# A change to a kernel

A Trainium2 kernel in raw Bass. Each change is traced through the code before it is run; then its result is given, and at the end why.

## The inputs

From the reference program:

~~~python
kernel_name = 'mk_perceiver_d1_seqx_r4_3a2d67'
~~~

The reference program's inputs, by name, type and shape:

~~~text
x: float32 [64, 64, 256]
ctx_1024: float32 [64, 256, 256]
L0_xattn_Wq: float32 [256, 256]
L0_xattn_bq: float32 [256]
L0_xattn_Wk: float32 [256, 256]
L0_xattn_bk: float32 [256]
L0_xattn_Wv: float32 [256, 256]
L0_xattn_bv: float32 [256]
L0_xattn_Wo: float32 [256, 256]
L0_xattn_bo: float32 [256]
L0_attn_w_qkv: float32 [256, 768]
L0_attn_b_qkv: float32 [768]
L0_attn_w_out: float32 [256, 256]
L0_attn_b_out: float32 [256]
L0_ffn_w_gate: float32 [1024, 256]
L0_ffn_w_up: float32 [1024, 256]
L0_ffn_w_down: float32 [256, 1024]
~~~

## The kernel

This version passes the check below. Parts that the changes do not touch are left out, as marked.

~~~python
import concourse.bass as bass
from concourse import mybir
from contextlib import ExitStack
F32 = mybir.dt.float32
BF16 = mybir.dt.bfloat16
ALU = mybir.AluOpType
ACT = mybir.ActivationFunctionType
AX = mybir.AxisListType
P = 128
L = 64
S = 256
D = 256
H = 16
E = D // H
KT = D // P
PAIRS = H // 2
INNER = 1024
IT = INNER // P
EPS = 1e-5
ROUND = 12582912.0
def block_kernel(nc, x, ctx_t, wq, bq, wk, bk, wv, bv, wo, bo, w_qkv, b_qk, b_v2, w_out, b_out,
                 w_gate, w_up, w_down, ident, q_mask, q_mask8, o_mask, i_mask, causal, out):
    B = x.shape[0]
    NT = B * L // P
    x_v = x.rearrange("(t b) l d -> t (b l) d", b=2)
# ... lines 26 to 28 left out
    with ctx:
        def sb(name, shape, dt=F32):
            return ctx.enter_context(nc.sbuf_tensor(name, shape, dt))
        def sem(name):
            return ctx.enter_context(nc.semaphore(name))
        bank = [ctx.enter_context(nc.psum_tensor(f"bank{i}", [P, 512], F32)) for i in range(8)]
        id_sb = sb("id_sb", [P, P])
        qm_sb = sb("qm_sb", [P, 4])
        qm8_sb = sb("qm8_sb", [P, 8])
        om_sb = sb("om_sb", [P, 2])
        im_sb = sb("im_sb", [P, 2])
        ca_sb = sb("ca_sb", [P, L])
        minus_half = sb("minus_half", [P, 1])
        wq_sb = sb("wq_sb", [P, KT, D])
        wk_sb = sb("wk_sb", [P, KT, D])
        wv_sb = sb("wv_sb", [P, KT, D])
        wo_sb = sb("wo_sb", [P, KT, D])
        bq_sb = sb("bq_sb", [P, KT])
        bk_sb = sb("bk_sb", [P, KT])
        bv_sb = sb("bv_sb", [P, D])
# ... lines 49 to 59 left out
        xn = sb("xn", [P, D])
        x_sb = sb("x_sb", [P, D])
        c_sb = [sb(f"c_sb{s}", [P, KT, S]) for s in range(2)]
        xnT = sb("xnT", [P, KT, P])
        qT = sb("qT", [P, KT, P])
        qbd = [sb(f"qbd{s}", [P, KT, 4, L]) for s in range(2)]
        kT = sb("kT", [P, KT, S])
        v_sb = [sb(f"v_sb{s}", [P, 2, D]) for s in range(2)]
        nmax = sb("nmax", [P, PAIRS])
        rsum = sb("rsum", [P, PAIRS])
        rinv = sb("rinv", [P, PAIRS])
        probs = sb("probs", [P, PAIRS, S])
        probsT = sb("probsT", [P, PAIRS, 2, P])
        o_half = sb("o_half", [P, KT, L])
        oT = sb("oT", [P, KT, P])
        qkT = [sb(f"qkT{s}", [P, 2 * KT, P]) for s in range(2)]
        qbd8 = [sb(f"qbd8{s}", [P, KT, 8, P]) for s in range(2)]
# ... lines 77 to 112 left out
        const_set = sem("const_set")
        def on_all(b):
            return b.rearrange("(a n) -> a n", a=1).to_broadcast([P, D])
        k_of = lambda w: w.rearrange("(k p) o -> p k o", p=P)
        SET1 = [(wq_sb[:], k_of(wq)), (bq_sb[:], bq), (id_sb[:], ident),
                (wk_sb[:], k_of(wk)), (bk_sb[:], bk), (qm_sb[:], q_mask),
                (wv_sb[:], k_of(wv)), (bv_sb[:], on_all(bv)), (om_sb[:], o_mask),
                (wo_sb[:], k_of(wo)), (bo_sb[:], on_all(bo))]
        SET2 = [(wqkv_sb[:], k_of(w_qkv)), (bqk_sb[:], b_qk),
                (bv2_sb[:], on_all(b_v2)), (wout_sb[:], k_of(w_out)),
# ... lines 123 to 128 left out
        c_in = [sem(f"c_in{s}") for s in range(2)]
# ... lines 130 to 134 left out
        xt_ev = sem("xt_ev")
        q_mm = sem("q_mm")
        q_ev = sem("q_ev")
        qbd_done = sem("qbd_done")
        k_mm = sem("k_mm")
        k_ev = sem("k_ev")
        v_mm = sem("v_mm")
        v_ev = sem("v_ev")
        s_mm = sem("s_mm")
        max_done = sem("max_done")
        exp_done = sem("exp_done")
        inv_done = sem("inv_done")
        norm_done = sem("norm_done")
        t_mm = sem("t_mm")
        pt_dve = sem("pt_dve")
        pt_act = sem("pt_act")
        pv_mm = sem("pv_mm")
        oh_done = sem("oh_done")
        o_ev = sem("o_ev")
        y_mm = sem("y_mm")
        y_ev = sem("y_ev")
        kp, vp, op, mp = bank[0], bank[1], bank[2], bank[3]
        sp = bank[4:8]
        k_ps = kp[:].rearrange("p (m s) -> p m s", m=KT)
        v_ps = vp[:].rearrange("p (m s) -> p m s", m=2)
        o_ps = op[:, 0:KT * P].rearrange("p (m h q) -> p m h q", m=KT, h=2)
        xt_ps = mp[:, 0:D].rearrange("p (k t) -> p k t", k=KT)
        q_ps = mp[:, D:2 * D].rearrange("p (m t) -> p m t", m=KT)
        y_ps = mp[:, 0:D]
        y2_ps = bank[7][:, 0:D]
        rows = lambda g: slice(64 * (g % 2), 64 * (g % 2) + 64)
# ... lines 166 to 172 left out
        def pe_q(pe, t):
            pe.wait_ge(xt_ev, t + 1)
            for m in range(KT):
                for k in range(KT):
                    last = nc.tensor.matmul(q_ps[:, m, :], wq_sb[:, k, m * P:(m + 1) * P],
                                            xnT[:, k, :], start=k == 0, stop=k == KT - 1)
            last.then_inc(q_mm, 1)
        def pe_kv(pe, t, s):
            b = t * 2 + s
            pe.wait_ge(c_in[s], (t + 1) * 16)
            pe.wait_ge(k_ev, b * 2)
            for m in range(KT):
                for k in range(KT):
                    last = nc.tensor.matmul(k_ps[:, m, :], wk_sb[:, k, m * P:(m + 1) * P],
                                            c_sb[s][:, k, :], start=k == 0, stop=k == KT - 1)
            last.then_inc(k_mm, 1)
            pe.wait_ge(v_ev, b)
            for kh in range(2):
                for k in range(KT):
                    last = nc.tensor.matmul(v_ps[:, kh, :], c_sb[s][:, k, kh * P:(kh + 1) * P],
                                            wv_sb[:, k, :], start=k == 0, stop=k == KT - 1)
            last.then_inc(v_mm, 1)
        def pe_scores(pe, t, s):
            b = t * 2 + s
            pe.wait_ge(k_ev, b * 2 + 2)
            pe.wait_ge(qbd_done, b + 1)
            for g in range(4):
                m = g // 2
                for u in range(2):
                    last = nc.tensor.matmul(
                        sp[g][:, u * S:(u + 1) * S],
                        qbd[s][rows(g), m, 2 * u:2 * u + 2, :].rearrange("p a q -> p (a q)"),
                        kT[rows(g), m, :], start=True, stop=True)
                last.then_inc(s_mm, 1)
        def pe_transpose(pe, t, s):
            b = t * 2 + s
            for g in range(4):
                pe.wait_ge(norm_done, b * 4 + g + 1)
                for u in range(2):
                    for kh in range(2):
                        c = (2 * u + kh) * P
                        last = nc.tensor.transpose(sp[g][:, c:c + P],
                                                   probs[:, 2 * g + u, kh * P:(kh + 1) * P], id_sb[:])
                last.then_inc(t_mm, 1)
        def pe_pv(pe, t, s):
            b = t * 2 + s
            pe.wait_ge(v_ev, b + 1)
            pe.wait_ge(o_ev, b)
            for m in range(KT):
                if m == 0:
                    pe.wait_ge(pt_dve, b * 3 + 2)
                else:
                    pe.wait_ge(pt_dve, b * 3 + 3)
                    pe.wait_ge(pt_act, b + 1)
                for kh in range(2):
                    for c in range(4):
                        j = 4 * m + c
                        last = nc.tensor.matmul(op[32 * c:32 * c + 32, m * P:(m + 1) * P],
                                                v_sb[s][:, kh, 32 * j:32 * j + 32],
                                                probsT[:, j, kh, :], start=kh == 0, stop=kh == 1)
            last.then_inc(pv_mm, 1)
        def pe_out(pe, t, last_tile):
            pe.wait_ge(o_ev, t * 2 + 2)
            if not last_tile:
                pe.wait_ge(q_ev, t * 2 + 4)
            for k in range(KT):
                last = nc.tensor.matmul(y_ps, oT[:, k, :], wo_sb[:, k, :],
                                        start=k == 0, stop=k == KT - 1)
            last.then_inc(y_mm, 1)
        def dve_stats(v, t, src, arrived=None):
            if arrived is not None:
                v.wait_ge(arrived[0], arrived[1])
            v.wait_ge(stats_s[0], t * 3)
            v.wait_ge(xn_s[0], t)
            nc.vector.bn_stats(stat[:], src).then_inc(stats_s[0], 1)
            v.drain()
            nc.vector.bn_aggr(mv[:], stat[:]).then_inc(stats_s[0], 1)
            v.wait_ge(stats_s[0], t * 3 + 2)
            v.wait_ge(rstd_s[0], t)
            nc.vector.tensor_scalar(vare[:], mv[:, 1:2], EPS, None, ALU.add).then_inc(stats_s[0], 1)
        stats_s, xn_s, rstd_s = [stats], [xn_done], [rstd_done]
        def dve_xn(v, t, src, free, per_tile=1):
            v.wait_ge(rstd_s[0], t + 1)
            v.wait_ge(free, t * per_tile)
            nc.vector.tensor_scalar(xn[:], src, mv[:, 0:1], rstd[:, 0:1],
                                    ALU.subtract, ALU.mult).then_inc(xn_s[0], 1)
        def dve_v(v, t, s):
            v.wait_ge(v_mm, t * 2 + s + 1)
            nc.vector.tensor_tensor(v_sb[s][:], v_ps, bv_sb[:].unsqueeze(1).to_broadcast([P, 2, D]),
                                    ALU.add).then_inc(v_ev, 1)
        def dve_pt(v, t, s):
            b = t * 2 + s
            for g in range(3):
                v.wait_ge(t_mm, b * 4 + g + 1)
                nc.vector.tensor_copy(probsT[:, 2 * g:2 * g + 2, :, :].rearrange("p a b c -> p (a b c)"),
                                      sp[g][:]).then_inc(pt_dve, 1)
        def dve_o(v, t, s):
            b = t * 2 + s
            v.wait_ge(pv_mm, b + 1)
            v.wait_ge(o_ev, b)
            nc.vector.tensor_scalar(o_half[:], o_ps[:, :, 0, :], om_sb[:, 0:1], None,
                                    ALU.mult).then_inc(oh_done, 1)
            v.wait_ge(oh_done, b + 1)
            nc.vector.scalar_tensor_tensor(oT[:, :, s * L:(s + 1) * L], o_ps[:, :, 1, :],
                                           om_sb[:, 1:2], o_half[:], ALU.mult,
                                           ALU.add).then_inc(o_ev, 1)
        def dve_y(v, t):
            v.wait_ge(y_mm, t + 1)
            v.wait_ge(xb_done, t + 1)
            r = x_all[:, bass.ds(t, 1), :].rearrange("p a d -> p (a d)")
            nc.vector.tensor_tensor(r, y_ps, r, ALU.add).then_inc(y_ev, 1)
        def dve_softmax(v, t, s):
            b = t * 2 + s
            def inverse(g):
                v.wait_ge(exp_done, b * 8 + 2 * g + 2)
                nc.vector.reciprocal(rinv[:, 2 * g:2 * g + 2], rsum[:, 2 * g:2 * g + 2])\
                  .then_inc(inv_done, 1)
            for g in range(4):
                v.wait_ge(s_mm, b * 4 + g + 1)
                nc.vector.tensor_reduce(nmax[:, 2 * g:2 * g + 2],
                                        sp[g][:].rearrange("p (u s) -> p u s", u=2), AX.X, ALU.max,
                                        negate=True).then_inc(max_done, 1)
                if g >= 1:
                    inverse(g - 1)
            inverse(3)
        def act_xt(a, t):
            a.wait_ge(xt_mm, t + 1)
            nc.scalar.activation(xnT[:], xt_ps, ACT.Copy).then_inc(xt_ev, 1)
        def act_q(a, t):
            a.wait_ge(q_mm, t + 1)
            a.wait_ge(qbd_done, t * 2)
            for m in range(KT):
                nc.scalar.activation(qT[:, m, :], q_ps[:, m, :], ACT.Identity,
                                     bias=bq_sb[:, m:m + 1]).then_inc(q_ev, 1)
        def act_k(a, t, s):
            a.wait_ge(k_mm, t * 2 + s + 1)
            for m in range(KT):
                nc.scalar.activation(kT[:, m, :], k_ps[:, m, :], ACT.Identity,
                                     bias=bk_sb[:, m:m + 1]).then_inc(k_ev, 1)
        def act_pt(a, t, s):
            b = t * 2 + s
            a.wait_ge(t_mm, b * 4 + 4)
            nc.scalar.activation(probsT[:, 6:8, :, :].rearrange("p a b c -> p (a b c)"), sp[3][:],
                                 ACT.Copy).then_inc(pt_act, 1)
        def act_exp(a, t, s):
            b = t * 2 + s
            for g in range(4):
                a.wait_ge(max_done, b * 4 + g + 1)
                for u in range(2):
                    j = 2 * g + u
                    nc.scalar.activation(probs[:, j, :], sp[g][:, u * S:(u + 1) * S], ACT.Exp,
                                         bias=nmax[:, j:j + 1],
                                         accum_out=rsum[:, j:j + 1]).then_inc(exp_done, 1)
        def pool_rstd(p, t):
            p.wait_ge(stats_s[0], t * 3 + 3)
            p.wait_ge(xn_s[0], t)
            nc.gpsimd.tensor_tensor(rstd[:], vare[:], minus_half[:], ALU.pow).then_inc(rstd_s[0], 1)
        def pool_xb(p, t):
            p.wait_ge(x_in, (t + 1) * 16)
            nc.gpsimd.tensor_tensor(x_all[:, bass.ds(t, 1), :].rearrange("p a d -> p (a d)"),
                                    x_sb[:], bo_sb[:], ALU.add).then_inc(xb_done, 1)
        def pool_qbd(p, t, s):
            p.wait_ge(q_ev, t * 2 + 2)
            if not isinstance(t, int) or t > 0:
                p.wait_ge(s_mm, t * 8 + 4 * s - 4)
            nc.gpsimd.tensor_tensor(
                qbd[s][:], qT[:, :, s * L:(s + 1) * L].unsqueeze(2).to_broadcast([P, KT, 4, L]),
                qm_sb[:].unsqueeze(1).unsqueeze(3).to_broadcast([P, KT, 4, L]),
                ALU.mult).then_inc(qbd_done, 1)
        def pool_norm(p, t, s):
            b = t * 2 + s
            for g in range(4):
                p.wait_ge(inv_done, b * 4 + g + 1)
                pr = probs[:, 2 * g:2 * g + 2, :]
                nc.gpsimd.tensor_tensor(pr, pr, rinv[:, 2 * g:2 * g + 2].unsqueeze(2)
                                        .to_broadcast([P, 2, S]), ALU.mult).then_inc(norm_done, 1)
        with nc.Block() as block:
            @block.sync
            def _(sp_):
                sp_.dma_start(x_sb[:], x_v[0]).then_inc(x_in, 16)
                sp_.dma_start(c_sb[0][:], c_v[0, 0]).then_inc(c_in[0], 16)
                for dst, src in SET1:
                    sp_.dma_start(dst, src).then_inc(w1_in, 16)
                sp_.dma_start(c_sb[1][:], c_v[0, 1]).then_inc(c_in[1], 16)
                for dst, src in SET2:
                    sp_.dma_start(dst, src).then_inc(w2_in, 16)
                for dst, src in SET3:
                    sp_.dma_start(dst, src).then_inc(w3_in, 16)
                with sp_.Fori(0, NT - 1) as t:
                    sp_.wait_ge(xn_done, t + 1)
                    sp_.wait_ge(xb_done, t + 1)
                    sp_.dma_start(x_sb[:], x_v[bass.ds(t + 1, 1)].rearrange("a p d -> (a p) d"))\
                       .then_inc(x_in, 16)
                    for s in range(2):
                        sp_.wait_ge(v_mm, t * 2 + s + 1)
                        sp_.dma_start(c_sb[s][:], c_v[bass.ds(t + 1, 1), s].rearrange(
                            "a p k s -> (a p) k s")).then_inc(c_in[s], 16)
            @block.tensor
            def _(pe):
                pe.wait_ge(w1_in, 16 * len(SET1))
                pe_xt(pe, 0)
                pe_q(pe, 0)
                pe_kv(pe, 0, 0)
                pe_scores(pe, 0, 0)
                def body(t, last):
                    pe_kv(pe, t, 1)
                    pe_transpose(pe, t, 0)
                    pe_pv(pe, t, 0)
                    if not last:
                        pe_xt(pe, t + 1)
                    pe_scores(pe, t, 1)
                    if not last:
                        pe_q(pe, t + 1)
                        pe_kv(pe, t + 1, 0)
                    pe_transpose(pe, t, 1)
                    pe_pv(pe, t, 1)
                    pe_out(pe, t, last)
                    if not last:
                        pe_scores(pe, t + 1, 0)
                body(0, False)
                with pe.Fori(1, NT - 1) as t:
                    body(t, False)
                body(NT - 1, True)
            @block.vector
            def _(v):
                nc.vector.memset(minus_half[:], -0.5).then_inc(const_set, 1)
                nc.vector.memset(ones[:], 1.0).then_inc(const_set, 1)
                dve_stats(v, 0, x_sb[:], (x_in, 16))
                dve_xn(v, 0, x_sb[:], xt_mm)
                v.wait_ge(w1_in, 16 * len(SET1))
                dve_v(v, 0, 0)
                dve_softmax(v, 0, 0)
                def body(t, last):
                    if not last:
                        dve_stats(v, t + 1, x_sb[:], (x_in, (t + 2) * 16))
                    dve_v(v, t, 1)
                    dve_pt(v, t, 0)
                    dve_o(v, t, 0)
                    if not last:
                        dve_xn(v, t + 1, x_sb[:], xt_mm)
                    dve_softmax(v, t, 1)
                    if not last:
                        dve_v(v, t + 1, 0)
                    dve_pt(v, t, 1)
                    dve_o(v, t, 1)
                    dve_y(v, t)
                    if not last:
                        dve_softmax(v, t + 1, 0)
                body(0, False)
                with v.Fori(1, NT - 1) as t:
                    body(t, False)
                body(NT - 1, True)
            @block.scalar
            def _(a):
                a.wait_ge(w1_in, 16 * len(SET1))
                act_xt(a, 0)
                act_q(a, 0)
                act_k(a, 0, 0)
                act_exp(a, 0, 0)
                def body(t, last):
                    act_k(a, t, 1)
                    act_pt(a, t, 0)
                    if not last:
                        act_xt(a, t + 1)
                    act_exp(a, t, 1)
                    if not last:
                        act_q(a, t + 1)
                        act_k(a, t + 1, 0)
                    act_pt(a, t, 1)
                    if not last:
                        act_exp(a, t + 1, 0)
                body(0, False)
                with a.Fori(1, NT - 1) as t:
                    body(t, False)
                body(NT - 1, True)
            @block.gpsimd
            def _(p):
                p.wait_ge(const_set, 2)
                pool_rstd(p, 0)
                p.wait_ge(w1_in, 16 * len(SET1))
                pool_xb(p, 0)
                pool_qbd(p, 0, 0)
                pool_qbd(p, 0, 1)
                pool_norm(p, 0, 0)
                def body(t, last):
                    if not last:
                        pool_rstd(p, t + 1)
                        pool_xb(p, t + 1)
                    pool_norm(p, t, 1)
                    if not last:
                        pool_qbd(p, t + 1, 0)
                        pool_qbd(p, t + 1, 1)
                        pool_norm(p, t + 1, 0)
                body(0, False)
                with p.Fori(1, NT - 1) as t:
                    body(t, False)
                body(NT - 1, True)
# ... lines 470 to 561 left out
        def dve_softmax2(v, t):
# ... lines 563 to 571 left out
            nc.vector.tensor_tensor(sc[:], sc[:], nmax2[:].unsqueeze(2).to_broadcast([P, 16, L]),
                                    ALU.subtract).then_inc(sub_done, 1)
        def dve_sum2(v, t):
            v.wait_ge(exp2_done, t + 1)
            nc.vector.tensor_reduce(rsum2[:], sc[:], AX.X, ALU.add).then_inc(sum2_done, 1)
            v.wait_ge(sum2_done, t + 1)
            nc.vector.reciprocal(rinv2[:], rsum2[:]).then_inc(inv2_done, 1)
        def dve_o2(v, t):
            v.wait_ge(pv2_mm, t + 1)
            for i in range(2):
                ps = o2_ps[i][:, 0:KT * P].rearrange("p (m h q) -> p m h q", m=KT, h=2)
                v.wait_ge(o2_ev, t * 2 + i)
                nc.vector.tensor_scalar(o_half2[:], ps[:, :, 0, :], om_sb[:, 0:1], None,
                                        ALU.mult).then_inc(oh2_done, 1)
                v.wait_ge(oh2_done, t * 2 + i + 1)
                nc.vector.scalar_tensor_tensor(oT2[:, :, i * L:(i + 1) * L], ps[:, :, 1, :],
                                               om_sb[:, 1:2], o_half2[:], ALU.mult,
                                               ALU.add).then_inc(o2_ev, 1)
        def dve_y2(v, t):
            v.wait_ge(y2_mm, t + 1)
# ... lines 592 to 635 left out
        def pool_xb2(p, t):
            p.wait_ge(xn2_done, t + 1)
            nc.gpsimd.tensor_tensor(at(t), at(t), bout_sb[:], ALU.add).then_inc(xb2_done, 1)
# ... lines 639 to 647 left out
                def body(t, par, ahead2, ahead1):
                    if ahead2:
                        pe_qk(pe, t + 2)
                    pe_transpose2(pe, t)
                    pe_pv2(pe, t, par)
                    if ahead1:
                        pe_scores2(pe, t + 1, 1 - par)
                    if ahead2:
                        pe_v2(pe, t + 2)
                    pe_out2(pe, t)
# ... lines 658 to 674 left out
                def body(t, par, ahead2, ahead1):
                    if ahead2:
                        dve_stats(v, t + 2, at(t + 2))
                        dve_xn(v, t + 2, at(t + 2), xt2_mm)
                        dve_qk(v, t + 2, par)
                    dve_o2(v, t)
                    if ahead1:
                        dve_softmax2(v, t + 1)
                        dve_sum2(v, t + 1)
                    if ahead2:
                        dve_v2(v, t + 2)
                    dve_y2(v, t)
# ... lines 687 to 694 left out
            def _(a):
                a.wait_ge(w2_in, 16 * len(SET2))
                for t in range(2):
                    act_xt2(a, t)
                    act_v2(a, t, t)
                act_exp2(a, 0)
                def body(t, par, ahead2, ahead1):
                    if ahead2:
                        act_xt2(a, t + 2)
                    act_pt2(a, t)
                    if ahead1:
                        act_exp2(a, t + 1)
                    if ahead2:
                        act_v2(a, t + 2, par)
                body(0, 0, True, True)
                body(1, 1, True, True)
                with a.Fori(1, NT // 2 - 1) as n:
                    body(n * 2, 0, True, True)
                    body(n * 2 + 1, 1, True, True)
                body(NT - 2, 0, False, True)
                body(NT - 1, 1, False, False)
            @block.gpsimd
            def _(p):
                p.wait_ge(w2_in, 16 * len(SET2))
                for t in range(2):
                    pool_rstd(p, t)
                    pool_xb2(p, t)
                    pool_qbd8(p, t, t)
                pool_norm2(p, 0)
                def body(t, par, ahead2, ahead1):
                    if ahead2:
                        pool_rstd(p, t + 2)
                        pool_qbd8(p, t + 2, par)
                    if ahead1:
                        pool_norm2(p, t + 1)
                    if ahead2:
                        pool_xb2(p, t + 2)
                body(0, 0, True, True)
                body(1, 1, True, True)
                with p.Fori(1, NT // 2 - 1) as n:
                    body(n * 2, 0, True, True)
                    body(n * 2 + 1, 1, True, True)
                body(NT - 2, 0, False, True)
                body(NT - 1, 1, False, False)
# ... lines 739 to 830 left out
        def round_ht(t, n, eng):
            return nc.vector.tensor_scalar(
                hqT[:, 4 * n:4 * n + 4, :].rearrange("p a b -> p (a b)"), h_ps[n][:],
                ROUND, -ROUND, ALU.add, ALU.add).then_inc(ht_ev, 1)
        def dve_ht(v, t):
            for n in range(2):
# ... lines 837 to 870 left out
        with nc.Block() as block:
            @block.sync
            def _(sp_):
                with sp_.Fori(0, NT // 2) as n:
                    for par in range(2):
                        sp_.wait_ge(fin_done, n * 2 + par + 1)
                        sp_.dma_start(out_v[bass.ds(n * 2 + par, 1)].rearrange("a p d -> (a p) d"),
                                      y_sb[par][:]).then_inc(out_done[par], 16)
                for par in range(2):
                    sp_.wait_ge(out_done[par], 16 * (NT // 2))
            @block.tensor
            def _(pe):
                pe.wait_ge(wabs_done, 3)
                nc.tensor.matmul(ws_ps, ones[:], w_abs[:], start=True, stop=True).then_inc(wsum_mm, 1)
                pe.wait_ge(wq_step, 9)
                pe_gate_up(pe, 0)
                def body(t, ahead):
                    if ahead:
                        pe_gate_up(pe, t + 1)
                    pe_down(pe, t)
                body(0, True)
                with pe.Fori(1, NT - 1) as t:
                    body(t, True)
                body(NT - 1, False)
            @block.vector
            def _(v):
# ... lines 897 to 903 left out
                v.wait_ge(wscale, 1)
                nc.vector.reciprocal(w_scale[:], w_mean[:]).then_inc(wscale, 1)
                v.wait_ge(wscale, 2)
                for i in range(3):
                    nc.vector.tensor_scalar(w_raw[i][:], w_raw[i][:], w_scale[:, i:i + 1], 1.0,
                                            ALU.mult, ALU.min).then_inc(wq_step, 1)
                    v.wait_ge(wq_step, 3 * i + 1)
                    nc.vector.tensor_scalar(w_raw[i][:], w_raw[i][:], -1.0, ROUND,
                                            ALU.max, ALU.add).then_inc(wq_step, 1)
                    v.wait_ge(wq_step, 3 * i + 2)
                    nc.vector.tensor_scalar(wb[i], w_raw[i][:], -ROUND, None,
                                            ALU.add).then_inc(wq_step, 1)
                v.wait_ge(y2_ev, NT)
                dve_stats(v, 0, at(0))
                dve_xn(v, 0, at(0), aq, 7)
                dve_quant_x(v, 0, 0)
                def body(t, par, ahead):
                    if ahead:
                        dve_stats(v, t + 1, at(t + 1))
                        dve_xn(v, t + 1, at(t + 1), aq, 7)
                        dve_quant_x(v, t + 1, 1 - par)
                    dve_hid(v, t, par)
                    dve_hq(v, t)
                    dve_ht(v, t)
                    dve_fin(v, t, par)
# ... lines 929 to 936 left out
            def _(a):
                act_xqt(a, 0)
                def body(t, par, ahead):
                    act_silu(a, t, par)
                    if ahead:
                        act_xqt(a, t + 1)
                    act_scale_h(a, t)
                body(0, 0, True)
                body(1, 1, True)
                with a.Fori(1, NT // 2 - 1) as n:
                    body(n * 2, 0, True)
                    body(n * 2 + 1, 1, True)
                body(NT - 2, 0, True)
                body(NT - 1, 1, False)
            @block.gpsimd
            def _(p):
                pool_rstd(p, 0)
                with p.Fori(1, NT) as t:
                    pool_rstd(p, t)
_NAMES = ["x", "ctx_t", "wq", "bq", "wk", "bk", "wv", "bv", "wo", "bo", "w_qkv", "b_qk", "b_v2", "w_out",
          "b_out", "w_gate", "w_up", "w_down", "ident", "q_mask", "q_mask8", "o_mask", "i_mask",
          "causal"]
def kernel(**inputs):
    import numpy as np
    import concourse.bacc as bacc
# ... lines 962 to 964 left out
    q_mask = (((p // E) % 4)[:, None] == np.arange(4)) * np.float32(E ** -0.5)
    q_mask8 = ((p // E)[:, None] == np.arange(8)) * np.float32(E ** -0.5)
    o_mask = ((p // E) % 2)[:, None] == np.arange(2)
    i_mask = (p // L)[:, None] == np.arange(2)
    big = np.float32(3e38)
    causal = np.where(np.arange(L)[None, :] <= (p % L)[:, None], big, -big)
    per_partition = lambda b: b.reshape(-1, P).T
    laid = [a["x"], a["ctx_1024"].transpose(0, 2, 1), a["L0_xattn_Wq"].T, per_partition(a["L0_xattn_bq"]),
# ... lines 973 to 975 left out
            a["L0_attn_w_out"], a["L0_attn_b_out"], a["L0_ffn_w_gate"].T, a["L0_ffn_w_up"].T,
            a["L0_ffn_w_down"].T, np.eye(P, dtype=np.float32), q_mask.astype(np.float32),
            q_mask8.astype(np.float32), o_mask.astype(np.float32), i_mask.astype(np.float32),
            causal.astype(np.float32)]
    nc = bacc.Bacc("TRN2", target_bir_lowering=False, num_devices=1)
    arrays, args = {}, []
    for name, v in zip(_NAMES, laid):
        v = np.ascontiguousarray(v)
        arrays[f"in_{name}"] = v
        args.append(nc.dram_tensor(f"in_{name}", v.shape, mybir.dt.from_np(v.dtype),
                                   kind="ExternalInput").ap())
    out = nc.dram_tensor("out", a["x"].shape, F32, kind="ExternalOutput").ap()
# ... lines 988 to 991 left out
~~~

## The check

Each version is built for the chip and then run in the instruction-level simulator with its race detector on. The run must end, and the outputs must be finite and agree with the reference within bounds. A version can fail by a data race, a semaphore race, a deadlock, NaN or inf, wrong values, a read of memory that it has not written, or a refusal by the build. The simulator fills memory that was never written with NaN and refuses most reads of bytes that still belong to an earlier tile. The race detector takes semaphore waits and drains, with what follows from them, as order. Queue order serves between TensorE's matmuls and transposes, except in the row-tile case below; on another engine it does not order a compute instruction's write after an earlier compute instruction's read, whatever the distance. It also counts as data races, when nothing orders them, two engines on one PSUM bank and 32-partition quadrant, reads included; two matmuls from different row tiles of one tiling mode into one bank and quadrant; and two Pool instructions in which different Q7 cores both read or both write the same 16 partitions, the cores being counted from each operand's start partition. A wait on an engine's compute instruction covers its earlier compute instructions. Most reads of SBUF or PSUM bytes last written under another tensor's name are refused, padding included.

## Change 1, to the kernel above

~~~diff
--- before.py
+++ after.py
@@ -3,6 +3,7 @@
 from contextlib import ExitStack
 F32 = mybir.dt.float32
 BF16 = mybir.dt.bfloat16
+F32R = mybir.dt.float32r
 ALU = mybir.AluOpType
 ACT = mybir.ActivationFunctionType
 AX = mybir.AxisListType
@@ -19,7 +20,7 @@
 EPS = 1e-5
 ROUND = 12582912.0
 def block_kernel(nc, x, ctx_t, wq, bq, wk, bk, wv, bv, wo, bo, w_qkv, b_qk, b_v2, w_out, b_out,
-                 w_gate, w_up, w_down, ident, q_mask, q_mask8, o_mask, i_mask, causal, out):
+                 w_gate, w_up, w_down, ident, q_mask, q_mask8, o_mask, i_mask, h_mask, causal, out):
     B = x.shape[0]
     NT = B * L // P
     x_v = x.rearrange("(t b) l d -> t (b l) d", b=2)
@@ -37,11 +38,14 @@
         qm8_sb = sb("qm8_sb", [P, 8])
         om_sb = sb("om_sb", [P, 2])
         im_sb = sb("im_sb", [P, 2])
+        hm_sb = sb("hm_sb", [P, 2 * E])
         ca_sb = sb("ca_sb", [P, L])
         minus_half = sb("minus_half", [P, 1])
         wq_sb = sb("wq_sb", [P, KT, D])
         wk_sb = sb("wk_sb", [P, KT, D])
         wv_sb = sb("wv_sb", [P, KT, D])
+        wkh, wkl = sb("wkh", [P, KT, D], F32R), sb("wkl", [P, KT, D], F32R)
+        wvh, wvl = sb("wvh", [P, KT, D], F32R), sb("wvl", [P, KT, D], F32R)
         wo_sb = sb("wo_sb", [P, KT, D])
         bq_sb = sb("bq_sb", [P, KT])
         bk_sb = sb("bk_sb", [P, KT])
@@ -60,17 +64,22 @@
         xn = sb("xn", [P, D])
         x_sb = sb("x_sb", [P, D])
         c_sb = [sb(f"c_sb{s}", [P, KT, S]) for s in range(2)]
+        ch = [sb(f"ch{s}", [P, KT, S], F32R) for s in range(2)]
+        cl = [sb(f"cl{s}", [P, KT, S], F32R) for s in range(2)]
         xnT = sb("xnT", [P, KT, P])
-        qT = sb("qT", [P, KT, P])
-        qbd = [sb(f"qbd{s}", [P, KT, 4, L]) for s in range(2)]
-        kT = sb("kT", [P, KT, S])
+        qh, ql = sb("qh", [P, KT, P], F32R), sb("ql", [P, KT, P], F32R)
+        qbh = [sb(f"qbh{s}", [P, KT, 4, L], F32R) for s in range(2)]
+        qbl = [sb(f"qbl{s}", [P, KT, 4, L], F32R) for s in range(2)]
+        kh_sb, kl_sb = sb("kh_sb", [P, KT, S], F32R), sb("kl_sb", [P, KT, S], F32R)
         v_sb = [sb(f"v_sb{s}", [P, 2, D]) for s in range(2)]
         nmax = sb("nmax", [P, PAIRS])
         rsum = sb("rsum", [P, PAIRS])
         rinv = sb("rinv", [P, PAIRS])
         probs = sb("probs", [P, PAIRS, S])
         probsT = sb("probsT", [P, PAIRS, 2, P])
-        o_half = sb("o_half", [P, KT, L])
+        rm = sb("rm", [P, KT, P])
+        r_sb = sb("r_sb", [P, KT, 2, L])
+        o_prod = sb("o_prod", [P, KT, 2, L])
         oT = sb("oT", [P, KT, P])
         qkT = [sb(f"qkT{s}", [P, 2 * KT, P]) for s in range(2)]
         qbd8 = [sb(f"qbd8{s}", [P, KT, 8, P]) for s in range(2)]
@@ -116,7 +125,7 @@
         k_of = lambda w: w.rearrange("(k p) o -> p k o", p=P)
         SET1 = [(wq_sb[:], k_of(wq)), (bq_sb[:], bq), (id_sb[:], ident),
                 (wk_sb[:], k_of(wk)), (bk_sb[:], bk), (qm_sb[:], q_mask),
-                (wv_sb[:], k_of(wv)), (bv_sb[:], on_all(bv)), (om_sb[:], o_mask),
+                (wv_sb[:], k_of(wv)), (bv_sb[:], on_all(bv)), (om_sb[:], o_mask), (hm_sb[:], h_mask),
                 (wo_sb[:], k_of(wo)), (bo_sb[:], on_all(bo))]
         SET2 = [(wqkv_sb[:], k_of(w_qkv)), (bqk_sb[:], b_qk),
                 (bv2_sb[:], on_all(b_v2)), (wout_sb[:], k_of(w_out)),
@@ -135,21 +144,28 @@
         xt_ev = sem("xt_ev")
         q_mm = sem("q_mm")
         q_ev = sem("q_ev")
+        ql_ev = sem("ql_ev")
         qbd_done = sem("qbd_done")
+        ch_done = sem("ch_done")
+        cl_done = sem("cl_done")
         k_mm = sem("k_mm")
         k_ev = sem("k_ev")
+        kl_ev = sem("kl_ev")
+        w_split = sem("w_split")
         v_mm = sem("v_mm")
         v_ev = sem("v_ev")
         s_mm = sem("s_mm")
         max_done = sem("max_done")
         exp_done = sem("exp_done")
         inv_done = sem("inv_done")
-        norm_done = sem("norm_done")
+        rm_done = sem("rm_done")
+        r_mm = sem("r_mm")
+        r_ev = sem("r_ev")
         t_mm = sem("t_mm")
         pt_dve = sem("pt_dve")
         pt_act = sem("pt_act")
         pv_mm = sem("pv_mm")
-        oh_done = sem("oh_done")
+        op_done = sem("op_done")
         o_ev = sem("o_ev")
         y_mm = sem("y_mm")
         y_ev = sem("y_ev")
@@ -158,6 +174,7 @@
         k_ps = kp[:].rearrange("p (m s) -> p m s", m=KT)
         v_ps = vp[:].rearrange("p (m s) -> p m s", m=2)
         o_ps = op[:, 0:KT * P].rearrange("p (m h q) -> p m h q", m=KT, h=2)
+        r_ps = kp[:, 0:D].rearrange("p (k t) -> p k t", k=KT)
         xt_ps = mp[:, 0:D].rearrange("p (k t) -> p k t", k=KT)
         q_ps = mp[:, D:2 * D].rearrange("p (m t) -> p m t", m=KT)
         y_ps = mp[:, 0:D]
@@ -179,51 +196,63 @@
             last.then_inc(q_mm, 1)
         def pe_kv(pe, t, s):
             b = t * 2 + s
-            pe.wait_ge(c_in[s], (t + 1) * 16)
-            pe.wait_ge(k_ev, b * 2)
-            for m in range(KT):
-                for k in range(KT):
-                    last = nc.tensor.matmul(k_ps[:, m, :], wk_sb[:, k, m * P:(m + 1) * P],
-                                            c_sb[s][:, k, :], start=k == 0, stop=k == KT - 1)
+            pe.wait_ge(ch_done, b + 1)
+            pe.wait_ge(cl_done, b + 1)
+            pe.wait_ge(kl_ev, b * 2)
+            if not isinstance(t, int) or t > 0:
+                pe.wait_ge(r_ev, b - 1)
+            for m in range(KT):
+                cols = slice(m * P, (m + 1) * P)
+                for n, (w, c) in enumerate(((wkh, ch), (wkh, cl), (wkl, ch))):
+                    for k in range(KT):
+                        last = nc.tensor.matmul(k_ps[:, m, :], w[:, k, cols], c[s][:, k, :],
+                                                start=n + k == 0, stop=n == 2 and k == KT - 1)
             last.then_inc(k_mm, 1)
             pe.wait_ge(v_ev, b)
             for kh in range(2):
-                for k in range(KT):
-                    last = nc.tensor.matmul(v_ps[:, kh, :], c_sb[s][:, k, kh * P:(kh + 1) * P],
-                                            wv_sb[:, k, :], start=k == 0, stop=k == KT - 1)
+                keys = slice(kh * P, (kh + 1) * P)
+                for n, (c, w) in enumerate(((ch, wvh), (ch, wvl), (cl, wvh))):
+                    for k in range(KT):
+                        last = nc.tensor.matmul(v_ps[:, kh, :], c[s][:, k, keys], w[:, k, :],
+                                                start=n + k == 0, stop=n == 2 and k == KT - 1)
             last.then_inc(v_mm, 1)
         def pe_scores(pe, t, s):
             b = t * 2 + s
             pe.wait_ge(k_ev, b * 2 + 2)
-            pe.wait_ge(qbd_done, b + 1)
+            pe.wait_ge(kl_ev, b * 2 + 2)
+            pe.wait_ge(qbd_done, b * 2 + 2)
             for g in range(4):
                 m = g // 2
                 for u in range(2):
-                    last = nc.tensor.matmul(
-                        sp[g][:, u * S:(u + 1) * S],
-                        qbd[s][rows(g), m, 2 * u:2 * u + 2, :].rearrange("p a q -> p (a q)"),
-                        kT[rows(g), m, :], start=True, stop=True)
+                    for n, (q, k) in enumerate(((qbh, kh_sb), (qbh, kl_sb), (qbl, kh_sb))):
+                        last = nc.tensor.matmul(
+                            sp[g][:, u * S:(u + 1) * S],
+                            q[s][rows(g), m, 2 * u:2 * u + 2, :].rearrange("p a q -> p (a q)"),
+                            k[rows(g), m, :], start=n == 0, stop=n == 2)
                 last.then_inc(s_mm, 1)
-        def pe_transpose(pe, t, s):
+        def pe_transpose(pe, t, s, last_one=False):
             b = t * 2 + s
             for g in range(4):
-                pe.wait_ge(norm_done, b * 4 + g + 1)
+                pe.wait_ge(exp_done, b * 8 + 2 * g + 2)
                 for u in range(2):
                     for kh in range(2):
                         c = (2 * u + kh) * P
                         last = nc.tensor.transpose(sp[g][:, c:c + P],
                                                    probs[:, 2 * g + u, kh * P:(kh + 1) * P], id_sb[:])
                 last.then_inc(t_mm, 1)
+            pe.wait_ge(rm_done, b + 1)
+            if not last_one:
+                pe.wait_ge(kl_ev, b * 2 + 4)
+            for m in range(KT):
+                last = nc.tensor.transpose(r_ps[:, m, :], rm[:, m, :], id_sb[:])
+            last.then_inc(r_mm, 1)
         def pe_pv(pe, t, s):
             b = t * 2 + s
             pe.wait_ge(v_ev, b + 1)
             pe.wait_ge(o_ev, b)
             for m in range(KT):
-                if m == 0:
-                    pe.wait_ge(pt_dve, b * 3 + 2)
-                else:
-                    pe.wait_ge(pt_dve, b * 3 + 3)
-                    pe.wait_ge(pt_act, b + 1)
+                pe.wait_ge(pt_dve, b * 2 + m + 1)
+                pe.wait_ge(pt_act, b * 2 + m + 1)
                 for kh in range(2):
                     for c in range(4):
                         j = 4 * m + c
@@ -234,7 +263,7 @@
         def pe_out(pe, t, last_tile):
             pe.wait_ge(o_ev, t * 2 + 2)
             if not last_tile:
-                pe.wait_ge(q_ev, t * 2 + 4)
+                pe.wait_ge(ql_ev, t * 2 + 4)
             for k in range(KT):
                 last = nc.tensor.matmul(y_ps, oT[:, k, :], wo_sb[:, k, :],
                                         start=k == 0, stop=k == KT - 1)
@@ -260,62 +289,87 @@
             v.wait_ge(v_mm, t * 2 + s + 1)
             nc.vector.tensor_tensor(v_sb[s][:], v_ps, bv_sb[:].unsqueeze(1).to_broadcast([P, 2, D]),
                                     ALU.add).then_inc(v_ev, 1)
+        def dve_k(v, t, s):
+            b = t * 2 + s
+            for m in range(KT):
+                v.wait_ge(k_ev, b * 2 + m + 1)
+                nc.vector.scalar_tensor_tensor(kl_sb[:, m, :], k_ps[:, m, :], bk_sb[:, m:m + 1],
+                                               kh_sb[:, m, :].bitcast(F32), ALU.add,
+                                               ALU.subtract).then_inc(kl_ev, 1)
+        def dve_q(v, t):
+            v.wait_ge(qbd_done, t * 4)
+            for m in range(KT):
+                v.wait_ge(q_ev, t * 2 + m + 1)
+                nc.vector.scalar_tensor_tensor(ql[:, m, :], q_ps[:, m, :], bq_sb[:, m:m + 1],
+                                               qh[:, m, :].bitcast(F32), ALU.add,
+                                               ALU.subtract).then_inc(ql_ev, 1)
         def dve_pt(v, t, s):
             b = t * 2 + s
-            for g in range(3):
+            for g in (0, 2):
                 v.wait_ge(t_mm, b * 4 + g + 1)
                 nc.vector.tensor_copy(probsT[:, 2 * g:2 * g + 2, :, :].rearrange("p a b c -> p (a b c)"),
                                       sp[g][:]).then_inc(pt_dve, 1)
+        def dve_inverse(v, t, s):
+            b = t * 2 + s
+            v.wait_ge(exp_done, b * 8 + 8)
+            v.wait_ge(rm_done, b)
+            nc.vector.reciprocal(rinv[:], rsum[:]).then_inc(inv_done, 1)
         def dve_o(v, t, s):
             b = t * 2 + s
             v.wait_ge(pv_mm, b + 1)
+            v.wait_ge(r_ev, b + 1)
             v.wait_ge(o_ev, b)
-            nc.vector.tensor_scalar(o_half[:], o_ps[:, :, 0, :], om_sb[:, 0:1], None,
-                                    ALU.mult).then_inc(oh_done, 1)
-            v.wait_ge(oh_done, b + 1)
-            nc.vector.scalar_tensor_tensor(oT[:, :, s * L:(s + 1) * L], o_ps[:, :, 1, :],
-                                           om_sb[:, 1:2], o_half[:], ALU.mult,
-                                           ALU.add).then_inc(o_ev, 1)
+            nc.vector.tensor_tensor(o_prod[:], o_ps, r_sb[:], ALU.mult).then_inc(op_done, 1)
+            v.wait_ge(op_done, b + 1)
+            nc.vector.tensor_tensor(oT[:, :, s * L:(s + 1) * L], o_prod[:, :, 0, :],
+                                    o_prod[:, :, 1, :], ALU.add).then_inc(o_ev, 1)
         def dve_y(v, t):
             v.wait_ge(y_mm, t + 1)
             v.wait_ge(xb_done, t + 1)
             r = x_all[:, bass.ds(t, 1), :].rearrange("p a d -> p (a d)")
             nc.vector.tensor_tensor(r, y_ps, r, ALU.add).then_inc(y_ev, 1)
-        def dve_softmax(v, t, s):
-            b = t * 2 + s
-            def inverse(g):
-                v.wait_ge(exp_done, b * 8 + 2 * g + 2)
-                nc.vector.reciprocal(rinv[:, 2 * g:2 * g + 2], rsum[:, 2 * g:2 * g + 2])\
-                  .then_inc(inv_done, 1)
+        def dve_max(v, t, s):
+            b = t * 2 + s
             for g in range(4):
                 v.wait_ge(s_mm, b * 4 + g + 1)
                 nc.vector.tensor_reduce(nmax[:, 2 * g:2 * g + 2],
                                         sp[g][:].rearrange("p (u s) -> p u s", u=2), AX.X, ALU.max,
                                         negate=True).then_inc(max_done, 1)
-                if g >= 1:
-                    inverse(g - 1)
-            inverse(3)
         def act_xt(a, t):
             a.wait_ge(xt_mm, t + 1)
             nc.scalar.activation(xnT[:], xt_ps, ACT.Copy).then_inc(xt_ev, 1)
         def act_q(a, t):
             a.wait_ge(q_mm, t + 1)
-            a.wait_ge(qbd_done, t * 2)
-            for m in range(KT):
-                nc.scalar.activation(qT[:, m, :], q_ps[:, m, :], ACT.Identity,
+            a.wait_ge(qbd_done, t * 4)
+            a.wait_ge(ql_ev, t * 2)
+            for m in range(KT):
+                nc.scalar.activation(qh[:, m, :], q_ps[:, m, :], ACT.Identity,
                                      bias=bq_sb[:, m:m + 1]).then_inc(q_ev, 1)
+        def act_c(a, t, s):
+            a.wait_ge(c_in[s], (t + 1) * 16)
+            if not isinstance(t, int) or t > 0:
+                a.wait_ge(v_mm, t * 2 + s - 1)
+            nc.scalar.activation(ch[s][:], c_sb[s][:], ACT.Copy).then_inc(ch_done, 1)
         def act_k(a, t, s):
             a.wait_ge(k_mm, t * 2 + s + 1)
             for m in range(KT):
-                nc.scalar.activation(kT[:, m, :], k_ps[:, m, :], ACT.Identity,
+                nc.scalar.activation(kh_sb[:, m, :], k_ps[:, m, :], ACT.Identity,
                                      bias=bk_sb[:, m:m + 1]).then_inc(k_ev, 1)
         def act_pt(a, t, s):
             b = t * 2 + s
-            a.wait_ge(t_mm, b * 4 + 4)
-            nc.scalar.activation(probsT[:, 6:8, :, :].rearrange("p a b c -> p (a b c)"), sp[3][:],
-                                 ACT.Copy).then_inc(pt_act, 1)
+            for g in (1, 3):
+                a.wait_ge(t_mm, b * 4 + g + 1)
+                nc.scalar.activation(probsT[:, 2 * g:2 * g + 2, :, :].rearrange("p a b c -> p (a b c)"),
+                                     sp[g][:], ACT.Copy).then_inc(pt_act, 1)
+        def act_r(a, t, s):
+            b = t * 2 + s
+            a.wait_ge(r_mm, b + 1)
+            a.wait_ge(op_done, b)
+            nc.scalar.activation(r_sb[:].rearrange("p m h q -> p m (h q)"), r_ps,
+                                 ACT.Copy).then_inc(r_ev, 1)
         def act_exp(a, t, s):
             b = t * 2 + s
+            a.wait_ge(inv_done, b)
             for g in range(4):
                 a.wait_ge(max_done, b * 4 + g + 1)
                 for u in range(2):
@@ -332,20 +386,27 @@
             nc.gpsimd.tensor_tensor(x_all[:, bass.ds(t, 1), :].rearrange("p a d -> p (a d)"),
                                     x_sb[:], bo_sb[:], ALU.add).then_inc(xb_done, 1)
         def pool_qbd(p, t, s):
-            p.wait_ge(q_ev, t * 2 + 2)
             if not isinstance(t, int) or t > 0:
                 p.wait_ge(s_mm, t * 8 + 4 * s - 4)
-            nc.gpsimd.tensor_tensor(
-                qbd[s][:], qT[:, :, s * L:(s + 1) * L].unsqueeze(2).to_broadcast([P, KT, 4, L]),
-                qm_sb[:].unsqueeze(1).unsqueeze(3).to_broadcast([P, KT, 4, L]),
-                ALU.mult).then_inc(qbd_done, 1)
-        def pool_norm(p, t, s):
-            b = t * 2 + s
-            for g in range(4):
-                p.wait_ge(inv_done, b * 4 + g + 1)
-                pr = probs[:, 2 * g:2 * g + 2, :]
-                nc.gpsimd.tensor_tensor(pr, pr, rinv[:, 2 * g:2 * g + 2].unsqueeze(2)
-                                        .to_broadcast([P, 2, S]), ALU.mult).then_inc(norm_done, 1)
+            for q, qb, ready in ((qh, qbh, q_ev), (ql, qbl, ql_ev)):
+                p.wait_ge(ready, t * 2 + 2)
+                nc.gpsimd.tensor_tensor(
+                    qb[s][:], q[:, :, s * L:(s + 1) * L].bitcast(F32).unsqueeze(2)
+                    .to_broadcast([P, KT, 4, L]),
+                    qm_sb[:].unsqueeze(1).unsqueeze(3).to_broadcast([P, KT, 4, L]),
+                    ALU.mult).then_inc(qbd_done, 1)
+        def pool_c(p, t, s):
+            p.wait_ge(ch_done, t * 2 + s + 1)
+            nc.gpsimd.tensor_tensor(cl[s][:], c_sb[s][:], ch[s][:].bitcast(F32),
+                                    ALU.subtract).then_inc(cl_done, 1)
+        def pool_rm(p, t, s):
+            b = t * 2 + s
+            p.wait_ge(inv_done, b + 1)
+            p.wait_ge(r_mm, b)
+            nc.gpsimd.tensor_tensor(rm[:].rearrange("p m (c e) -> p (m c) e", c=4),
+                                    rinv[:].unsqueeze(2).to_broadcast([P, PAIRS, 2 * E]),
+                                    hm_sb[:].unsqueeze(1).to_broadcast([P, PAIRS, 2 * E]),
+                                    ALU.mult).then_inc(rm_done, 1)
         with nc.Block() as block:
             @block.sync
             def _(sp_):
@@ -364,12 +425,14 @@
                     sp_.dma_start(x_sb[:], x_v[bass.ds(t + 1, 1)].rearrange("a p d -> (a p) d"))\
                        .then_inc(x_in, 16)
                     for s in range(2):
-                        sp_.wait_ge(v_mm, t * 2 + s + 1)
+                        sp_.wait_ge(ch_done, t * 2 + s + 1)
+                        sp_.wait_ge(cl_done, t * 2 + s + 1)
                         sp_.dma_start(c_sb[s][:], c_v[bass.ds(t + 1, 1), s].rearrange(
                             "a p k s -> (a p) k s")).then_inc(c_in[s], 16)
             @block.tensor
             def _(pe):
                 pe.wait_ge(w1_in, 16 * len(SET1))
+                pe.wait_ge(w_split, 4)
                 pe_xt(pe, 0)
                 pe_q(pe, 0)
                 pe_kv(pe, 0, 0)
@@ -384,7 +447,7 @@
                     if not last:
                         pe_q(pe, t + 1)
                         pe_kv(pe, t + 1, 0)
-                    pe_transpose(pe, t, 1)
+                    pe_transpose(pe, t, 1, last)
                     pe_pv(pe, t, 1)
                     pe_out(pe, t, last)
                     if not last:
@@ -400,30 +463,45 @@
                 dve_stats(v, 0, x_sb[:], (x_in, 16))
                 dve_xn(v, 0, x_sb[:], xt_mm)
                 v.wait_ge(w1_in, 16 * len(SET1))
+                for n, (w, h, l) in enumerate(((wk_sb, wkh, wkl), (wv_sb, wvh, wvl))):
+                    nc.vector.tensor_copy(h[:], w[:]).then_inc(w_split, 1)
+                    v.wait_ge(w_split, 2 * n + 1)
+                    nc.vector.tensor_tensor(l[:], w[:], h[:].bitcast(F32),
+                                            ALU.subtract).then_inc(w_split, 1)
+                dve_q(v, 0)
+                dve_k(v, 0, 0)
                 dve_v(v, 0, 0)
-                dve_softmax(v, 0, 0)
+                dve_max(v, 0, 0)
                 def body(t, last):
                     if not last:
                         dve_stats(v, t + 1, x_sb[:], (x_in, (t + 2) * 16))
+                    dve_k(v, t, 1)
+                    dve_inverse(v, t, 0)
                     dve_v(v, t, 1)
                     dve_pt(v, t, 0)
                     dve_o(v, t, 0)
                     if not last:
                         dve_xn(v, t + 1, x_sb[:], xt_mm)
-                    dve_softmax(v, t, 1)
+                    dve_max(v, t, 1)
+                    if not last:
+                        dve_q(v, t + 1)
+                        dve_k(v, t + 1, 0)
+                    dve_inverse(v, t, 1)
                     if not last:
                         dve_v(v, t + 1, 0)
                     dve_pt(v, t, 1)
                     dve_o(v, t, 1)
                     dve_y(v, t)
                     if not last:
-                        dve_softmax(v, t + 1, 0)
+                        dve_max(v, t + 1, 0)
                 body(0, False)
                 with v.Fori(1, NT - 1) as t:
                     body(t, False)
                 body(NT - 1, True)
             @block.scalar
             def _(a):
+                act_c(a, 0, 0)
+                act_c(a, 0, 1)
                 a.wait_ge(w1_in, 16 * len(SET1))
                 act_xt(a, 0)
                 act_q(a, 0)
@@ -432,14 +510,18 @@
                 def body(t, last):
                     act_k(a, t, 1)
                     act_pt(a, t, 0)
+                    act_r(a, t, 0)
                     if not last:
                         act_xt(a, t + 1)
+                        act_c(a, t + 1, 0)
                     act_exp(a, t, 1)
                     if not last:
                         act_q(a, t + 1)
                         act_k(a, t + 1, 0)
                     act_pt(a, t, 1)
-                    if not last:
+                    act_r(a, t, 1)
+                    if not last:
+                        act_c(a, t + 1, 1)
                         act_exp(a, t + 1, 0)
                 body(0, False)
                 with a.Fori(1, NT - 1) as t:
@@ -449,20 +531,23 @@
             def _(p):
                 p.wait_ge(const_set, 2)
                 pool_rstd(p, 0)
+                pool_c(p, 0, 0)
+                pool_c(p, 0, 1)
                 p.wait_ge(w1_in, 16 * len(SET1))
                 pool_xb(p, 0)
                 pool_qbd(p, 0, 0)
                 pool_qbd(p, 0, 1)
-                pool_norm(p, 0, 0)
                 def body(t, last):
+                    pool_rm(p, t, 0)
                     if not last:
                         pool_rstd(p, t + 1)
                         pool_xb(p, t + 1)
-                    pool_norm(p, t, 1)
-                    if not last:
+                        pool_c(p, t + 1, 0)
                         pool_qbd(p, t + 1, 0)
+                    pool_rm(p, t, 1)
+                    if not last:
+                        pool_c(p, t + 1, 1)
                         pool_qbd(p, t + 1, 1)
-                        pool_norm(p, t + 1, 0)
                 body(0, False)
                 with p.Fori(1, NT - 1) as t:
                     body(t, False)
@@ -955,7 +1040,7 @@
                     pool_rstd(p, t)
 _NAMES = ["x", "ctx_t", "wq", "bq", "wk", "bk", "wv", "bv", "wo", "bo", "w_qkv", "b_qk", "b_v2", "w_out",
           "b_out", "w_gate", "w_up", "w_down", "ident", "q_mask", "q_mask8", "o_mask", "i_mask",
-          "causal"]
+          "h_mask", "causal"]
 def kernel(**inputs):
     import numpy as np
     import concourse.bacc as bacc
@@ -966,6 +1051,7 @@
     q_mask8 = ((p // E)[:, None] == np.arange(8)) * np.float32(E ** -0.5)
     o_mask = ((p // E) % 2)[:, None] == np.arange(2)
     i_mask = (p // L)[:, None] == np.arange(2)
+    h_mask = (p // L)[:, None] == (np.arange(2 * E) // E)[None, :]
     big = np.float32(3e38)
     causal = np.where(np.arange(L)[None, :] <= (p % L)[:, None], big, -big)
     per_partition = lambda b: b.reshape(-1, P).T
@@ -976,6 +1062,7 @@
             a["L0_attn_w_out"], a["L0_attn_b_out"], a["L0_ffn_w_gate"].T, a["L0_ffn_w_up"].T,
             a["L0_ffn_w_down"].T, np.eye(P, dtype=np.float32), q_mask.astype(np.float32),
             q_mask8.astype(np.float32), o_mask.astype(np.float32), i_mask.astype(np.float32),
+            h_mask.astype(np.float32),
             causal.astype(np.float32)]
     nc = bacc.Bacc("TRN2", target_bir_lowering=False, num_devices=1)
     arrays, args = {}, []
~~~

### Trace

1. Hunks in order.
- `F32R` is defined; `h_mask` joins the signature, `_NAMES`, `laid` and `SET1` (into `hm_sb`).
- New SBUF: `wkh/wkl/wvh/wvl`, `ch/cl`, `qh/ql`, `qbh/qbl`, `kh_sb/kl_sb` (F32R), `rm`, `r_sb`, `o_prod`.
- New semaphores: `ql_ev`, `ch_done`, `cl_done`, `kl_ev`, `w_split`, `rm_done`, `r_mm`, `r_ev`, `op_done`; `norm_done` and `oh_done` go.
- `r_ps` aliases `kp[:, 0:D]`, bank 0.
- `pe_kv`, `pe_scores`: three-term groups, new waits.
- `pe_transpose`: waits on `exp_done`, adds transposes of `rm` into bank 0.
- `pe_pv`: new counts; `pe_out`: waits on `ql_ev`.
- VectorE: `dve_k`, `dve_q`, `dve_inverse`, `dve_max`, new `dve_o`, `dve_pt` on banks 4 and 6.
- ScalarE: `act_c`, `act_r`, `act_pt` on banks 5 and 7.
- Pool: `pool_qbd` twice per call, `pool_c`, `pool_rm`; `pool_norm` goes.
- The `c_sb` reload waits on `ch_done`, `cl_done`; the engine bodies are reordered.

2. Legality and space. Pool operands are all SBUF and start at partition 0. `dve_k`, `dve_q` and the first `dve_o` instruction each take one PSUM tensor input. F32R tensors are written only by engines, so no DMA casts. The Trainium skill does not say which engines may write F32R or by how much it rounds; this stays open as a build and accuracy risk. Growth is about 28 KiB per partition; lines 49 to 59 and 77 to 112 are left out, so no total can be formed.

3. Values. Pair j = 4m+c has score partitions (h', q). `rm[(h',q), m, 32c+e] = rinv[(h',q), 4m+c] * (h' == e//16)`. Transposed, partition p = 32c+e holds the factor at column (h', q), nonzero where h' equals `(p // E) % 2`, which is the old `o_mask`. The product with `o_ps` and the sum over h reproduce the normalised result. `start=n + k == 0` opens each group once, and groups in one bank run one after another. The arithmetic matches.

4. Bank 0, ScalarE against VectorE. The Trainium skill, "PSUM — Partial Sum Buffer", states that two engines on one bank and quadrant collide, reads against reads and disjoint columns included. `k_ps` is all of bank 0: m=0 is columns 0 to 255, m=1 is 256 to 511, all 128 partitions. For b=0:
- `act_k`: `a.wait_ge(k_mm, 1)`, then reads `k_ps[:, 0, :]` (`k_ev` 1), then reads `k_ps[:, 1, :]` (`k_ev` 2), with no wait between.
- `dve_k`: m=0 does `v.wait_ge(k_ev, b * 2 + m + 1)`, which is `k_ev >= 1`, and reads `k_ps[:, 0, :]`.

Is VectorE's m=0 read ordered with ScalarE's m=1 read? The wait for 1 covers only the m=0 activation. VectorE's earlier waits in the preamble are `x_in`, `stats`, `rstd`, `w1_in`, `w_split` and `q_ev` up to 2, none of which follows `act_k`. In the other direction, `act_k` never waits on `kl_ev`. The two reads share bank 0 in all four quadrants, unordered. At b=5 the wait is 11 while the second activation gives 12, so the gap recurs on every trip. This is a data race.

5. Bank 3, the same shape, earlier. `q_ps = mp[:, D:2 * D]`: m=0 is columns 256 to 383, m=1 is 384 to 511. For t=0:
- `act_q` waits `q_mm >= 1`, `qbd_done >= 0`, `ql_ev >= 0`, then issues two activations, `q_ev` 1 and 2.
- `dve_q` waits `qbd_done >= 0`, then for m=0 `v.wait_ge(q_ev, t * 2 + m + 1)`, which is 1, and reads `q_ps[:, 0, :]`.

The m=1 activation waits on nothing from VectorE: `ql_ev >= t * 2` names the previous tile and is 0 here. VectorE's m=0 read waits on nothing after the first activation. Both read bank 3 with no order between them. `dve_q(v, 0)` precedes `dve_k(v, 0, 0)`, so this race is met first.

6. Does anything stop the run before that point? TensorE waits `w_split >= 4`. VectorE reaches the split after `dve_xn(v, 0, ...)`, which needs `xt_mm >= 0` and `rstd >= 1`; `pool_rstd(p, 0)` is Pool's first job. `w_split` runs 1, wait 1, 2, 3, wait 3, 4. `act_c` waits `c_in[s] >= 16`, and `pool_c` waits `ch_done` 1 and 2. `w1_in` follows `len(SET1)`, now 12. `pe_xt` is left out. Every printed wait up to `dve_q(v, 0)` can be met.

7. Deadlock in the body, t=0. `pe_kv(0,1)` needs `kl_ev >= 2` from the preamble. `pe_transpose(0,0)` needs `exp_done` 8, `rm_done` 1 and `kl_ev` 4. VectorE runs `dve_k(0,1)` (after `act_k(0,1)`), then `dve_inverse` gives `inv_done` 1, and `pool_rm` gives `rm_done` 1. `pe_scores(0,1)` needs `qbd_done` 4, reached in the preamble. `pe_kv(1,0)` needs `cl_done` 3 and `r_ev` 1: `act_r(0,0)` and `act_c(1,0)` precede `act_exp(0,1)`, and `act_c(1,0)` needs `v_mm` 1. `pool_qbd(1,0)` stands ahead of `pool_rm(0,1)` and needs `ql_ev` 4 from `dve_q(1)`, which precedes `dve_inverse(0,1)`. On the last trip `last_one` drops the `kl_ev` wait that no further `dve_k` would meet. No cycle appears.

8. Bank 0 reuse by `r_ps`. The transposes wait `kl_ev >= b * 2 + 4`, which covers both `dve_k` reads of b+1 and, through `k_ev`, both activations. For the last b, `pe_scores` has already waited `kl_ev >= b * 2 + 2`. `pe_kv(b)` waits `r_ev >= b - 1`, which is `act_r(b-2)`; the transposes for b-1 come after `pe_kv(b)` in TensorE order. These waits hold.

9. Remaining reuse. `rsum` is guarded by `a.wait_ge(inv_done, b)`, `rinv` by `rm_done >= b`, `rm` by `r_mm >= b`, `r_sb` by `op_done >= b`, `o_prod` by `o_ev >= b`. `cl[s]` is rewritten after `ch_done`, which follows the `v_mm` wait in `act_c`. `kh_sb` is rewritten after `k_mm`, which follows `kl_ev >= b * 2` and the earlier score matmuls. With `norm_done` gone, the transposes into `sp[g]` follow `exp_done`, which follows `max_done`. `pe_pv` counts two copies per engine per b, matching `b * 2 + m + 1`.

10. Weighing. The bank 3 conflict between `dve_q` m=0 and `act_q` m=1 lacks an ordering on every schedule and arises in the first tile; the bank 0 conflict of step 4 follows it. A refusal over F32R operands or space would come earlier, at the build, but no printed line shows one. A values fault could only be judged after the run. The forecast is a data race on a PSUM bank.

Verdict before the run: it fails with a data race (chance of passing: 6 in 100).

### Result

The version failed with a data race.

~~~text
PsumBankConflict: PSUM bank conflict (core 0): DVE READ(bank3) and the earlier Activation READ(bank3) both use PSUM bank 3, partitions 0-31, and nothing orders them: the earlier instruction is Activation instruction #5 and engine DVE is only synchronized with Activation instructions through #4.
Prior Instruction I-1157 : ACT Activation out=[dt.float32r@qh_set+128:[[256, 128], [1, 128]]] in=[dt.float32@bank3_set+384:[[512, 128], [1, 128]], dt.float32@bq_sb_set+1:[[2, 128], [1, 1]], 1, 0] func=ActivationFunctionType.Identity  update:S[q_ev]++1
Current Instruction I-853 : DVE TensorScalarPtr wait:S[q_ev]>=1 out=[dt.float32r@ql_set:[[256, 128], [1, 128]]] in=[dt.float32@bank3_set+256:[[512, 128], [1, 128]], dt.float32@bq_sb_set:[[2, 128], [1, 1]], dt.float32@qh_set:[[256, 128], [1, 128]]] op0=AluOpType.add reverse0=False op1=AluOpType.subtract reverse1=False apply_transpose=False is_tensor_scalar_addr=False is_scalar_tensor_tensor=True is_tensor_tensor_scan=False negate_second_output=False  update:S[ql_ev]++1
~~~

## Trying a fix

Step 5 found this: Activation #5 is the m=1 read at bank3+384, while the DVE m=0 read at bank3+256 waits only for `q_ev>=1`, covering #4. Step 4 has the same slip on `k_ev`. Each VectorE reader must wait for both activations before reading the bank.

~~~diff
--- before.py
+++ after.py
@@ -293,5 +293,5 @@
             b = t * 2 + s
             for m in range(KT):
-                v.wait_ge(k_ev, b * 2 + m + 1)
+                v.wait_ge(k_ev, b * 2 + 2)
                 nc.vector.scalar_tensor_tensor(kl_sb[:, m, :], k_ps[:, m, :], bk_sb[:, m:m + 1],
                                                kh_sb[:, m, :].bitcast(F32), ALU.add,
@@ -300,5 +300,5 @@
             v.wait_ge(qbd_done, t * 4)
             for m in range(KT):
-                v.wait_ge(q_ev, t * 2 + m + 1)
+                v.wait_ge(q_ev, t * 2 + 2)
                 nc.vector.scalar_tensor_tensor(ql[:, m, :], q_ps[:, m, :], bq_sb[:, m:m + 1],
                                                qh[:, m, :].bitcast(F32), ALU.add,
~~~

Both activations of a tile now end before VectorE touches bank 3 or bank 0, and neither activation waits on the VectorE reads that follow, so no cycle arises. The counts `t * 2 + 2` and `b * 2 + 2` are reached by the two increments per call. Other printed PSUM sharing and buffer reuse looks ordered. What remains is the accuracy of the F32R three-term sums and a conflict resting on left-out lines; passing is likely. Chance of passing: 85 in 100.

The patched version passed the check.

The run confirms both waits together, the build, and the bounds in the simulator; the patched version was not run on a chip. The patch cures the fault. The `dve_k` hunk was not run alone. It gives up only the overlap of VectorE's m=0 read with the m=1 activation, which sharing a bank forbids. "must wait for both activations" is too strong: making the m=1 activation wait for VectorE's m=0 read would also order them.

## Why change 1 failed

The rule that decides the case comes from the Trainium skill, "PSUM — Partial Sum Buffer": two engines on one bank and quadrant at once collide, reads and disjoint columns included. Before the change ScalarE alone read `q_ps` and `k_ps`, so its two pieces could follow each other with no reader on another engine beside them. By that page a chip is harmed when the reads overlap: status 1004 and mostly wrong read data.

The trace in hindsight. Step 5 decided it. One figure is false: step 2's growth of about 28 KiB. The new tensors take 33,920 bytes per partition and the removed `qT`, `qbd`, `kT` and `o_half` took 7,680, so the growth is 26,240 bytes, about 25.6 KiB; the forecast did not rest on it. The recount confirms step 4's 11 against 12 at b=5 and the 12 entries of `SET1`. Step 4's bank 0 race was not reported, since the run stopped earlier, but the patched version changes that wait too. The result settles step 2's doubts: the build accepted the F32R operands and the space, and the patched version met the bounds in the simulator. Step 6 leaned on the left-out `pe_xt`, and step 2 could form no space total; both said so.

To carry over. When a change adds a second engine reading a PSUM tile that another engine evacuates in pieces, check that each of its reads is ordered, one way or the other, against each access of the first engine to that bank and quadrant. A wait for the matching piece alone leaves the later pieces unordered, unless they in turn wait for the read.
